# A change to a kernel

A Trainium2 kernel in Tile. Each change is traced through the code before it is run; then its result is given, and at the end why.

## The inputs

From the reference program:

~~~python
kernel_name = 'mk_seq_preln_d2_jaxref_r4_53f6dd'
~~~

The reference program's inputs, by name, type and shape:

~~~text
L0_attn_x: float32 [4, 1024, 256]
L0_attn_ln_w: float32 [256]
L0_attn_ln_b: float32 [256]
L0_attn_Wi: float32 [64, 256]
L0_attn_bi: float32 [64]
L0_attn_Wf: float32 [64, 256]
L0_attn_bf: float32 [64]
L0_attn_Wz: float32 [64, 256]
L0_attn_bz: float32 [64]
L0_attn_Wo: float32 [64, 256]
L0_attn_bo: float32 [64]
L0_attn_Wp: float32 [256, 64]
L0_attn_bp: float32 [256]
L0_ffn_w12: float32 [8, 1024, 256]
L0_ffn_w3: float32 [8, 256, 512]
L0_ffn_gate_w: float32 [8, 256]
L1_attn_Q: float32 [64, 256, 16]
L1_attn_K: float32 [64, 256, 16]
L1_attn_V: float32 [64, 256, 16]
L1_attn_W: float32 [256, 64, 16]
L1_ffn_gate_w: bfloat16 [32, 256]
L1_ffn_bias: float32 [32]
L1_ffn_W1: bfloat16 [32, 256, 128]
L1_ffn_W3: bfloat16 [32, 256, 128]
L1_ffn_W2: bfloat16 [32, 128, 256]
L1_ffn_sw1: bfloat16 [128, 256]
L1_ffn_sw3: bfloat16 [128, 256]
L1_ffn_sw2: bfloat16 [256, 128]
~~~

## The kernel

This version passes the check below. Parts that the changes do not touch are left out, as marked.

~~~python
from contextlib import ExitStack
import concourse.bass as bass
import concourse.tile as tile
from concourse import mybir
from concourse._compat import with_exitstack
from concourse.masks import make_identity
F32 = mybir.dt.float32
BF16 = mybir.dt.bfloat16
I32 = mybir.dt.int32
AF = mybir.ActivationFunctionType
ALU = mybir.AluOpType
AX = mybir.AxisListType
PSUM = bass.MemoryType.PSUM
DRAM = bass.MemoryType.DRAM
P = 128
B, S, D = 4, 1024, 256
NC_ = D // P
NT = S // P
TT = B * NT
EPS = 1e-5
N0 = 64
E0, H0, K0 = 8, 512, 2
QROWS = B * S + P
NQ_A = -(-(B * S - E0 * (P - 1)) // P)
NQ_1 = (B * S + E0 * (P - 1)) // P
NQT = (B * S * K0 + E0 * (P - 1)) // P
NH, DH = 16, 64
# ... lines 28 to 35 stand in the diff
def block_kernel(
    ctx: ExitStack,
    tc: tile.TileContext,
    x_in,
    ln_wb,
    w_gates,
# ... lines 42 to 56 left out
    s_w1,
    s_w3,
    s_w2,
    out,
):
    nc = tc.nc
    const = ctx.enter_context(tc.tile_pool(name="const", bufs=1))
    xres = ctx.enter_context(tc.tile_pool(name="xres", bufs=1))
# ... lines 65 to 74 stand in the diff
            for b in (2 * pr, 2 * pr + 1):
                half = slice(hf * NT // 2, (hf + 1) * NT // 2)
                nc.sync.dma_start(out=x[b][:, half, :D], in_=x_view[b][:, half, :])
    ident = const.tile([P, P], F32, name="ident")
# ... lines 79 to 84 stand in the diff
        nc.vector.reciprocal(r, r)
        return r
    def ln_stats(pool, b, name):
        mv = pool.tile([P, NT, 2], F32, name=f"mv_{name}", tag="ln_mv")
        for i in range(NT):
            st = pool.tile([P, 6], F32, name=f"st_{name}_{i}", tag="ln_st")
            nc.vector.bn_stats(st, x[b][:, i, :D])
            nc.vector.bn_aggr(mv[:, i, :], st)
        return mv, rstd(pool, mv[:, :, 1], name)
    def normalized_T(pool, ps_pool, ps_tag, b, mv, r, name, evacuate, keep=None, bufs=None):
        for g in range(NT // 4):
            pts = [
                ps_pool.tile([P, 512], F32, name=f"pt_{name}_{g}_{c}", tag=ps_tag)
                for c in range(NC_)
            ]
            for q in range(4):
                i = 4 * g + q
                xn = pool.tile([P, D], F32, name=f"xn_{name}_{i}", tag="ln_xn", bufs=bufs)
                nc.vector.tensor_scalar(
                    xn, x[b][:, i, :D], mv[:, i, 0:1], r[:, i : i + 1], ALU.subtract, ALU.mult
                )
                if keep is not None:
                    keep(i, xn)
                for c in range(NC_):
                    nc.tensor.transpose(
                        pts[c][:, q * P : (q + 1) * P], xn[:, c * P : (c + 1) * P], ident
                    )
# ... lines 112 to 126 stand in the diff
        mid = ph.enter_context(tc.tile_pool(name="l2_mid", bufs=2))
        sm = ph.enter_context(tc.tile_pool(name="l2_small", bufs=2))
        ps_t = ph.enter_context(tc.tile_pool(name="l2_pst", bufs=2, space=PSUM))
        ps_h = ph.enter_context(tc.tile_pool(name="l2_psh", bufs=1, space=PSUM))
        ps_y = ph.enter_context(tc.tile_pool(name="l2_psy", bufs=1, space=PSUM))
        mixer = ExitStack()
        ps_g = mixer.enter_context(tc.tile_pool(name="l1_psg", bufs=2, space=PSUM))
        big = mixer.enter_context(tc.tile_pool(name="l1_big", bufs=1))
        NU = NT
        HT0 = NT // 2
        HS = S // 2
# ... lines 138 to 147 left out
        nc.scalar.dma_start(out=bp_t, in_=b_p.partition_broadcast(P))
        gate0_t = wff.tile([P, NC_, E0], F32, name="gate0_t")
        nc.scalar.dma_start(out=gate0_t, in_=gate0)
        w12_t = wff.tile([P, E0, NC_, 2 * H0], F32, name="w12_t")
        w3_t = wff.tile([P, E0, H0 // P, D], F32, name="w3_t")
        for e in range(E0):
            nc.sync.dma_start(out=w12_t[:, e], in_=w12[e])
# ... lines 155 to 168 stand in the diff
        def iota_f(name, n, step, base, channel):
            ti = rt.tile([P, n], I32, name=f"{name}_i", tag=f"iota_{n}")
            nc.gpsimd.iota(ti, pattern=[[step, n]], base=base, channel_multiplier=channel)
            tf = rt.tile([P, n], F32, name=name)
            nc.gpsimd.tensor_copy(tf, ti)
            return tf
        base1 = iota_f("base1", E0, QROWS, 1, 0)
        whole = iota_f("whole", B * S // P, P, 0, 0)
        tile_no = iota_f("tile_no", NQT, 1, 0, 0)
        expert_no = iota_f("expert_no", E0, 1, 0, 0)
        lane = iota_f("lane", E0, 0, -1, 1)
        runs = {}
        slots = rt.tile([P, TT, E0], F32, name="slots0")
        chosen = rt.tile([P, K0, TT], F32, name="chosen")
        prob = keep0.tile([P, K0, TT], F32, name="prob0")
# ... lines 184 to 195 stand in the diff
                in_=src, in_offset=None,
            ).ins
            for before in sent[-LAG + 1 :]:
                tc.declare_no_dep(i, before, reason="different rows")
            if len(sent) >= LAG:
                wait_for(i, sent[-LAG].name, "lag")
            sent.append(i)
        def stats(u, name):
            pr, hf = units0[u]
# ... lines 205 to 211 stand in the diff
            for par in range(2):
                r = sm.tile([P, HT0], F32, name=f"r_{name}_{par}", tag="r", bufs=4)
                nc.scalar.activation(r, var[par], AF.Sqrt, bias=eps_t)
                nc.vector.reciprocal(out[par], r)
        def transposed(u, name, evacuate):
            tiles = tiles_of(u)
            for par in range(2):
                xns = []
# ... lines 220 to 226 stand in the diff
                for c in range(NC_):
                    pt = ps_t.tile([P, HS], F32, name=f"pt_{name}_{par}_{c}", tag="t")
                    for q in range(HT0):
                        nc.tensor.transpose(
                            pt[:, q * P : (q + 1) * P], xns[q][:, c * P : (c + 1) * P], ident
                        )
                    evacuate(c, par, pt)
        carry = {}
        def tiles_of(u):
            pr, hf = units0[u]
            return [(2 * pr + par, hf * HT0 + q) for par in range(2) for q in range(HT0)]
        def l1_unit(u):
            pr, hf = units0[u]
            nm = f"l1_{u}"
            var = stats(u, nm)
            r1 = [sm.tile([P, HT0], F32, name=f"r1_{u}_{par}", tag=f"r1_{par}") for par in range(2)]
# ... lines 243 to 250 left out
            xT = xtp.tile([P, 2, NC_, HS], F32, name=f"l1_xT{u}", tag="xT")
# ... lines 252 to 320 left out
        def l2_route(u):
# ... lines 322 to 325 left out
            xT = xtp.tile([P, 2, NC_, HS], F32, name=f"l2_xT{u}", tag="xT")
# ... lines 327 to 338 left out
            top = sm.tile([P, NU, 8], F32, name=f"top_{u}", tag="top")
            rep = sm.tile([P, NU, 2 * E0], F32, name=f"rep_{u}", tag="rep")
# ... lines 341 to 347 left out
            t0 = u * NU
            ts = slice(t0, t0 + NU)
            run = sm.tile([P, NU + 1, E0], F32, name=f"run_{u}", tag="run")
# ... lines 351 to 357 left out
            pp = ps_t.tile([P, NU, E0], F32, name=f"pos_{u}", tag="t")
            nc.tensor.matmul(pp, lower, msk, start=True, stop=False)
            nc.tensor.matmul(pp, ones, run[:, :NU, :], start=False, stop=True)
            slot = slots[:, ts, :]
            nc.vector.tensor_add(slot, pp, base1.unsqueeze(1).to_broadcast([P, NU, E0]))
            nc.vector.tensor_mul(slot, slot, msk)
            srt = sm.tile([P, NU, 8], F32, name=f"srt_{u}", tag="srt")
            for n in range(NU):
                nc.vector.max(srt[:, n, :], slot[:, n, :])
            for k in range(K0):
                nc.vector.tensor_scalar(row[:, k, ts], srt[:, :, k], 1.0, None, ALU.subtract)
# ... lines 369 to 375 stand in the diff
            nc.vector.tensor_mul(pr, pr, msk)
            den = sm.tile([P, NU], F32, name=f"den_{u}", tag="den")
            nc.vector.tensor_reduce(den, pr, AX.X, ALU.add)
            nc.vector.reciprocal(den, den)
            nc.vector.tensor_mul(pr, pr, den.unsqueeze(2).to_broadcast([P, NU, E0]))
            for k in range(K0):
                pk = sm.tile([P, NU, E0], F32, name=f"pk_{u}_{k}", tag="pk")
                nc.vector.tensor_tensor(
                    pk, slot, srt[:, :, k : k + 1].to_broadcast([P, NU, E0]), ALU.is_equal
                )
                nc.vector.tensor_mul(pk, pk, pr)
                nc.vector.tensor_reduce(prob[:, k, ts], pk, AX.X, ALU.add)
        def l2_lengths(u, name):
            pn = ps_t.tile([P, E0], F32, name=f"pn_{name}", tag="t")
            nc.tensor.matmul(pn, ones, runs[u][:, NU, :], start=True, stop=True)
            return pn
# ... lines 392 to 398 stand in the diff
            )
            cnt = rt.tile([P, E0], F32, name=f"cnt_{name}")
            nc.vector.tensor_reduce(cnt, more, AX.X, ALU.add)
            return cnt
        def l2_cum(cnt, name):
            n = cnt.shape[-1]
            cum = rt.tile([P, n], F32, name=f"cum_{name}")
            nc.vector.tensor_tensor_scan(cum, ones[:, :n], cnt, 0.0, ALU.mult, ALU.add)
            return cum
        def l2_shift(cum, cnt, start, base, name):
            sh = rt.tile([P, E0], F32, name=f"shift_{name}")
# ... lines 410 to 483 left out
        def l2_load(t, src, n):
            xg = mid.tile([P, D + 2], F32, name=f"xg0_{t}", tag="xg", bufs=5)
# ... lines 486 to 492 left out
            for before in sent[n - LAG : n]:
                wait_for(i, before.name, "rows of the queue")
# ... lines 495 to 502 left out
            xgT = mid.tile([P, NC_, P], F32, name=f"xgT0_{t}", tag="xgT", bufs=3)
            nc.vector.tensor_copy(xgT, pt)
            return xgT
        pace = [None]
# ... lines 507 to 511 left out
            ph1 = ps_h.tile([P, H0], F32, name=f"ph1_{t}", tag="h1")
# ... lines 513 to 520 left out
            hid = mid.tile([P, H0], F32, name=f"hid0_{t}", tag="hid")
# ... lines 522 to 537 left out
            ys = mid.tile([P, D], F32, name=f"ys0_{t}", tag="ys", bufs=4)
# ... lines 539 to 543 left out
        def l2_experts(tiles, behind):
            n = len(tiles)
            xgs = {j: l2_load(j, *tiles[j][1:]) for j in range(AHEAD0)}
            xgTs, hids, hidTs = {}, {}, {}
# ... lines 548 to 550 left out
            for t in range(n + 2):
# ... lines 552 to 555 left out
                if 1 <= t <= n:
                    hidTs[t - 1] = l2_hidden_T(t - 1, hids[t - 1][0])
                if t == T_LATE:
                    mixer.close()
                    late.append(ph.enter_context(tc.tile_pool(name="l2_psl", bufs=2, space=PSUM)))
                bank = ps_y.tile([P, 2, D], F32, name=f"pxy_{t}", tag="y")
                if t >= 2:
                    py = bank[:, 1]
                    if t >= T_LATE:
                        py = late[0].tile([P, D], F32, name=f"py_{t}", tag="py")
                    l2_out(t - 2, hidTs.pop(t - 2), hids.pop(t - 2)[1], py)
# ... lines 567 to 577 stand in the diff
                        ap=back_i[:, k, col + n : col + n + 1], axis=0
                    ),
                ).ins
                if k == 0:
                    wait_for(gather, behind_inst.name, "two gathers a step")
                ygs.append(yg)
            def add():
                for k in range(K0):
                    nc.vector.scalar_tensor_tensor(
                        x[b][:, i, :D], ygs[k], prob[:, k, u * NU + n : u * NU + n + 1],
                        x[b][:, i, :D], ALU.mult, ALU.add,
                    )
            return add
# ... lines 591 to 611 left out
        back1 = l2_back(slice(0, 2 * NU), 2 * NU, [shA, shB1], [done], "1")
# ... lines 613 to 621 left out
        zero = sm.tile([P, D + 2], F32, name="zero1", tag="xn", bufs=4)
# ... lines 623 to 627 left out
        cumB = l2_cum(seg, "B")
        shB2 = l2_shift(cumB[:, E0:], seg[:, E0:], cnt1, NQ_A, "B2")
        half = (NQT - NQ_A) // 2
        listed.append(l2_tiles(cumB, [shB1, shB2], NQ_A, 0, half, "B"))
        listed.append(l2_tiles(cumB, [shB1, shB2], NQ_A, half, NQT - NQ_A - half, "C"))
        back2 = l2_back(slice(2 * NU, 4 * NU), 2 * NU, [shA, shB1, shB2], [done, cnt1], "2")
        first = in_sequence(0)
        adds = {}
        def behind(t):
# ... lines 637 to 647 stand in the diff
            for j in range(exp_i.shape[-1])
        ]
# ... lines 650 to 658 stand in the diff
        mid = ph.enter_context(tc.tile_pool(name="l3_mid", bufs=2))
        ps_s = ph.enter_context(tc.tile_pool(name="l3_pss", bufs=4, space=PSUM))
        ps_t = ph.enter_context(tc.tile_pool(name="l3_pst", bufs=2, space=PSUM))
        ps_a = ph.enter_context(tc.tile_pool(name="l3_psa", bufs=2, space=PSUM))
        NP = NH // 2
        HT = NT // 2
        ident_b = wat.tile([P, P], BF16, name="ident_b")
        nc.vector.tensor_copy(ident_b, ident)
        mask = wat.tile([P, HT * P], F32, name="mask_a")
        nc.gpsimd.memset(mask, 0.0)
        nc.gpsimd.affine_select(
            out=mask[:, 3 * P :], in_=mask[:, 3 * P :], compare_op=ALU.is_ge, fill=-MASKED, base=0,
            pattern=[[-1, P]], channel_multiplier=1,
# ... lines 672 to 674 left out
        nc.gpsimd.iota(sel_i, pattern=[[6, NT], [1, 2], [2, 3]], base=0, channel_multiplier=-1)
# ... lines 676 to 684 left out
        for cols in (slice(0, P), slice(P, NH * DH)):
# ... lines 686 to 733 left out
                    m = sm.tile([P, 2], F32, name=f"nm_{nm}_{i}_{par}", tag="nm", bufs=8)
# ... lines 735 to 819 left out
        paced = []
        GROUPS = [(0, 1), (2, 3), (4,), (5,), (6,), (7,)]
        units = [(b, p, g) for b in range(B) for p in range(NP) for g in range(len(GROUPS))]
        qs, ks, vs, ls, ys, pas, pes, pTs = {}, {}, {}, {}, {}, {}, {}, {}
        def project(b, p, what):
            if what == 0:
                qs[b, p] = l3_project(b, p, xTs[b], "q", wq_t, -1.0 / 256.0)
            elif what == 1:
                ks[b, p] = l3_project(b, p, xTs[b], "k", wk_t, 1.0)
            else:
                vs[b, p] = l3_project_v(b, p, xTs[b])
        for what in range(3):
            project(0, 0, what)
        n = len(units)
# ... lines 834 to 849 stand in the diff
            if 1 <= u <= n:
                b, p, g = units[u - 1]
                pTs[u - 1] = l3_transpose(f"{b}_{p}_{g}", GROUPS[g], pes.pop(u - 1))
            if u >= 2:
                b, p, g = units[u - 2]
                tiles = GROUPS[g]
                hf = tiles[0] // HT
                if tiles[0] % HT == 0:
                    pas[hf] = ps_a.tile([P, 512], F32, name=f"pa_{b}_{p}_{hf}", tag="a")
# ... lines 859 to 1106 stand in the diff
    def chunks(w):
        return w.reshape(NC_, P, -1).transpose(1, 0, 2)
    a = "L0_attn_"
    arrays = {
        "x_in": g[a + "x"],
        "ln_wb": np.stack([g[a + "ln_w"], g[a + "ln_b"]], -1).reshape(NC_, P, 2).transpose(1, 0, 2),
# ... lines 1113 to 1147 left out
~~~

## The check

Each version is built for the chip and then run in the instruction-level simulator with its race detector on. The run must end, and the outputs must be finite and agree with the reference within bounds. A version can fail by a data race, a semaphore race, a deadlock, NaN or inf, wrong values, a read of memory that it has not written, or a refusal by the build. The simulator fills memory that was never written with NaN and refuses most reads of bytes that still belong to an earlier tile. Tile gives a tile its slot at its first write; tiles of one tag take their slots in the order in which the code first writes them, while other ready work may be reordered; a deadlock over slots is found when the kernel is built.

## Change 1, to the kernel above

~~~diff
--- before.py
+++ after.py
@@ -28,8 +28,8 @@
 E1, I1, K1 = 32, 128, 4
 CAP = 2 * (2 * 512) * K1 // E1
 NSLOT = E1 * CAP
-NJ = NSLOT // P
-NTAB = 8
+XP = D + 2 + K1 + 1
+FAR = 1 << 20
 LOWEST = -3.0e38
 MASKED = -1.0e30
 @with_exitstack
@@ -65,10 +65,9 @@
     dram = ctx.enter_context(tc.tile_pool(name="dram", bufs=1, space=DRAM))
     x_view = x_in.rearrange("b (i p) d -> b p i d", p=P)
     out_view = out.rearrange("b (i p) d -> b p i d", p=P)
-    x = [xres.tile([P, NT, D + 2], F32, name=f"x{b}", tag=f"x{b}") for b in range(B)]
+    x = [xres.tile([P, NT, XP], F32, name=f"x{b}", tag=f"x{b}") for b in range(B)]
     xtp = ctx.enter_context(tc.tile_pool(name="xT", bufs=2))
     taken = ExitStack()
-    ygp = taken.enter_context(tc.tile_pool(name="yg0", bufs=4))
     keep0 = taken.enter_context(tc.tile_pool(name="keep0", bufs=1))
     for pr in range(B // 2):
         for hf in range(2):
@@ -79,6 +78,14 @@
     make_identity(nc, ident)
     eps_t = const.tile([P, 1], F32, name="eps_t")
     nc.gpsimd.memset(eps_t, EPS)
+    lower = const.tile([P, P], F32, name="lower0")
+    nc.gpsimd.memset(lower, 1.0)
+    nc.gpsimd.affine_select(
+        out=lower, in_=lower, compare_op=ALU.is_gt, fill=0.0, base=0,
+        pattern=[[1, P]], channel_multiplier=-1,
+    )
+    ones = const.tile([P, P], F32, name="ones0")
+    nc.gpsimd.memset(ones, 1.0)
     def rstd(pool, var, name):
         r = pool.tile([P, NT], F32, name=f"r_{name}", tag="ln_r")
         nc.scalar.activation(r, var, AF.Sqrt, bias=eps_t)
@@ -112,15 +119,21 @@
             for c in range(NC_):
                 evacuate(c, g * 512, pts[c])
     xTs = {}
-    def l3_prepare(b, sm, ps, tag):
+    def l3_prepare(b, sm, ps, tag, bufs):
         nm = f"l3_{b}"
         mv, r = ln_stats(sm, b, nm)
         xT = xtp.tile([P, NC_, S], F32, name=f"l3_xT{b}", tag="xT")
         normalized_T(
             sm, ps, tag, b, mv, r, nm,
-            lambda c, t0, pt: nc.vector.tensor_copy(xT[:, c, t0 : t0 + 512], pt),
+            lambda c, t0, pt: nc.vector.tensor_copy(xT[:, c, t0 : t0 + 512], pt), bufs=bufs,
         )
         return xT
+    def wait_for(i, name, why):
+        tc.add_manual_dep(
+            i, name,
+            mybir.DependencyInfo(mybir.DependencyClass.Sync, mybir.DependencyReason.DATA),
+            reason=why,
+        )
     with ExitStack() as ph:
         wff = ph.enter_context(tc.tile_pool(name="w_ffn", bufs=1))
         rt = ph.enter_context(tc.tile_pool(name="l2_route", bufs=1))
@@ -155,14 +168,6 @@
             nc.sync.dma_start(out=w3_t[:, e], in_=w3[e])
         xe_d = dram.tile([E0 * QROWS + P, D + 2], F32, name="xe_d")
         yq_d = dram.tile([NQT * P, D], F32, name="yq_d")
-        lower = rt.tile([P, P], F32, name="lower0")
-        nc.gpsimd.memset(lower, 1.0)
-        nc.gpsimd.affine_select(
-            out=lower, in_=lower, compare_op=ALU.is_gt, fill=0.0, base=0,
-            pattern=[[1, P]], channel_multiplier=-1,
-        )
-        ones = rt.tile([P, P], F32, name="ones0")
-        nc.gpsimd.memset(ones, 1.0)
         zero = sm.tile([P, D + 2], F32, name="zero0", tag="xn", bufs=4)
         nc.gpsimd.memset(zero, 0.0)
         nc.sync.dma_start(out=xe_d[E0 * QROWS :, :], in_=zero)
@@ -184,12 +189,6 @@
         row = rt.tile([P, K0, TT], I32, name="row0")
         LAG = 8
         sent = []
-        def wait_for(i, name, why):
-            tc.add_manual_dep(
-                i, name,
-                mybir.DependencyInfo(mybir.DependencyClass.Sync, mybir.DependencyReason.DATA),
-                reason=why,
-            )
         def scatter(idx, src):
             i = nc.gpsimd.indirect_dma_start(
                 out=xe_d, out_offset=bass.IndirectOffsetOnAxis(ap=idx, axis=0),
@@ -205,7 +204,7 @@
             for b, i in tiles_of(u):
                 st = sm.tile([P, 6], F32, name=f"st_{name}_{b}_{i}", tag="st", bufs=4)
                 nc.vector.bn_stats(st, x[b][:, i, :D])
-                nc.vector.bn_aggr(x[b][:, i, D:], st)
+                nc.vector.bn_aggr(x[b][:, i, D : D + 2], st)
             half = slice(hf * HT0, (hf + 1) * HT0)
             return [x[2 * pr + par][:, half, D + 1] for par in range(2)]
         def rstd0(var, out, name):
@@ -220,7 +219,7 @@
                 for b, i in tiles[par * HT0 : (par + 1) * HT0]:
                     xn = sm.tile([P, D + 2], F32, name=f"xn_{name}_{b}_{i}", tag="xn", bufs=4)[:, :D]
                     nc.vector.tensor_scalar(
-                        xn, x[b][:, i, :D], x[b][:, i, D : D + 1], x[b][:, i, D + 1 :],
+                        xn, x[b][:, i, :D], x[b][:, i, D : D + 1], x[b][:, i, D + 1 : D + 2],
                         ALU.subtract, ALU.mult,
                     )
                     xns.append(xn)
@@ -369,7 +368,7 @@
                 nc.vector.tensor_copy(chosen[:, k, ts], srt[:, :, k])
             for n, (b, i) in enumerate(tiles):
                 for k in range(K0):
-                    scatter(row[:, k, t0 + n : t0 + n + 1], x[b][:, i, :])
+                    scatter(row[:, k, t0 + n : t0 + n + 1], x[b][:, i, : D + 2])
             pr = sm.tile([P, NU, E0], F32, name=f"pr_{u}", tag="pr")
             nc.vector.tensor_sub(pr, sc[:, :, :E0], top[:, :, 0:1].to_broadcast([P, NU, E0]))
             nc.scalar.activation(pr, pr, AF.Exp)
@@ -392,7 +391,8 @@
         def l2_count(pn, op, name):
             n = 2 * NU + 1 if op == ALU.is_le else 4 * NU
             first = 1 if op == ALU.is_le else 0
-            more = rt.tile([P, E0, n - first], F32, name=f"more_{name}", tag="more")
+            more = sm.tile([P, D + 2], F32, name=f"more_{name}", tag="xn", bufs=4)
+            more = more[:, : E0 * (n - first)].rearrange("p (e n) -> p e n", e=E0)
             nc.vector.tensor_tensor(
                 more, whole[:, first:n].unsqueeze(1).to_broadcast([P, E0, n - first]),
                 pn.unsqueeze(2).to_broadcast([P, E0, n - first]), op,
@@ -567,11 +567,11 @@
                 if t + 2 < n:
                     xgTs[t + 2] = l2_rows_T(t + 2, xgs.pop(t + 2), bank)
                 behind(t)
-        def l2_take(u, n, back_i, col, rows, behind_inst):
+        def l2_take(u, n, back_i, col, rows, behind_inst, pool, tag):
             b, i = tiles_of(u)[n]
             ygs = []
             for k in range(K0):
-                yg = ygp.tile([P, D], F32, name=f"yg0_{u}_{n}_{k}", tag="yg")
+                yg = pool.tile([P, D], F32, name=f"yg0_{u}_{n}_{k}", tag=tag, bufs=4)
                 gather = nc.gpsimd.indirect_dma_start(
                     out=yg, out_offset=None, in_=yq_d[: rows * P, :],
                     in_offset=bass.IndirectOffsetOnAxis(
@@ -637,11 +637,11 @@
             j = t - NQ_1 - 1
             if 0 <= j < len(first):
                 u, n = first[j]
-                adds[j] = l2_take(u, n, back1, u * NU, NQ_1, pace[0])
+                adds[j] = l2_take(u, n, back1, u * NU, NQ_1, pace[0], mid, "yg")
             if 2 <= j < len(first) + 2:
                 adds.pop(j - 2)()
             if j == NT + 4:
-                xTs[0] = l3_prepare(0, sm, ps_t, "t")
+                xTs[0] = l3_prepare(0, sm, ps_t, "t", 2)
         tiles = [
             (exp_i[0:1, j : j + 1], src_i[0:1, j : j + 1], n)
             for (exp_i, src_i), n in zip(listed, (nsent1, len(sent), len(sent)))
@@ -650,9 +650,178 @@
         with tc.manual_schedule(engines={mybir.EngineType.PE}):
             l2_experts(tiles, behind)
         later = [
-            (lambda inst, u=u, n=n: l2_take(u, n, back2, (u - 2) * NU, NQT, inst))
+            (lambda inst, pool, u=u, n=n: l2_take(u, n, back2, (u - 2) * NU, NQT, inst, pool, "ln_xn"))
             for u, n in in_sequence(2)
         ]
+    l4 = ctx.enter_context(tc.tile_pool(name="l4", bufs=1, side="right"))
+    l4s = ctx.enter_context(tc.tile_pool(name="l4_small", bufs=1, side="right"))
+    xs_d = dram.tile([NSLOT, XP], F32, name="xs_d")
+    yt_d = dram.tile([B * S * K1, D], F32, name="yt_d")
+    gate1_t = l4.tile([P, NC_, E1], F32, name="gate1_t")
+    nc.gpsimd.dma_start(out=gate1_t, in_=gate1)
+    sw1_t = l4.tile([P, NC_, I1], F32, name="sw1_t")
+    nc.gpsimd.dma_start(out=sw1_t, in_=s_w1)
+    sw3_t = l4.tile([P, NC_, I1], F32, name="sw3_t")
+    nc.gpsimd.dma_start(out=sw3_t, in_=s_w3)
+    sw2_t = l4.tile([P, D], F32, name="sw2_t")
+    nc.gpsimd.dma_start(out=sw2_t, in_=s_w2)
+    bias1_t = l4.tile([P, E1], F32, name="bias1_t")
+    nc.sync.dma_start(out=bias1_t, in_=bias1.partition_broadcast(P))
+    def l4_iota(name, n, step, base, channel):
+        ti = l4s.tile([P, n], I32, name=f"{name}_i", tag=f"iota{n}")
+        nc.gpsimd.iota(ti, pattern=[[step, n]], base=base, channel_multiplier=channel)
+        tf = l4.tile([P, n], F32, name=name)
+        nc.vector.tensor_copy(tf, ti)
+        return tf
+    slot1 = l4_iota("slot1", E1, CAP, 1, 0)
+    slot_no = l4_iota("slot_no", NSLOT // P, P, 1, 1)
+    choice = l4_iota("choice", K1, 1, -FAR, 0)
+    tok4 = l4_iota("tok4", TT, K1 * P, 0, K1)
+    for b in range(B):
+        nc.vector.tensor_copy(x[b][:, :, XP - 1], tok4[:, b * NT : (b + 1) * NT])
+    zeros1 = l4s.tile([P, 512], F32, name="zeros1", tag="shid", bufs=2)[:, :XP]
+    nc.gpsimd.memset(zeros1, 0.0)
+    xs_rows = xs_d.rearrange("(g p j) w -> g p j w", p=P, j=8)
+    for g in range(NSLOT // (8 * P)):
+        nc.sync.dma_start(out=xs_rows[g], in_=zeros1.unsqueeze(1).to_broadcast([P, 8, XP]))
+    yt_rows = yt_d.rearrange("(t p k) d -> t p k d", p=P, k=K1)
+    for t in range(TT):
+        nc.sync.dma_start(out=yt_rows[t], in_=zeros1[:, :D].unsqueeze(1).to_broadcast([P, K1, D]))
+    gates1 = l4.tile([P, TT, K1], F32, name="gates1")
+    class Scatters:
+        LAG = 8
+        def __init__(self, out, bound):
+            self.out, self.bound, self.sent = out, bound, []
+        def __call__(self, idx, src):
+            i = nc.gpsimd.indirect_dma_start(
+                out=self.out, out_offset=bass.IndirectOffsetOnAxis(ap=idx, axis=0),
+                in_=src, in_offset=None, bounds_check=self.bound, oob_is_err=False,
+            ).ins
+            for before in self.sent[-self.LAG + 1 :]:
+                tc.declare_no_dep(i, before, reason="different rows")
+            if len(self.sent) >= self.LAG:
+                wait_for(i, self.sent[-self.LAG].name, "lag")
+            self.sent.append(i)
+        def wait(self, i):
+            for before in self.sent[-self.LAG :]:
+                wait_for(i, before.name, "rows")
+    to_slots = Scatters(xs_d, NSLOT - 1)
+    to_tokens = Scatters(yt_d, B * S * K1 - 1)
+    runs1 = []
+    hid1 = {}
+    def l4_route(b, h, sm, ps, tag):
+        nm = f"l4_{b}_{h}"
+        HT = NT // 2
+        half = slice(h * HT, (h + 1) * HT)
+        for i in range(h * HT, (h + 1) * HT):
+            st = l4s.tile([P, 6], F32, name=f"st_{nm}_{i}", tag="st1")
+            nc.vector.bn_stats(st, x[b][:, i, :D])
+            nc.vector.bn_aggr(x[b][:, i, D : D + 2], st)
+        r = l4s.tile([P, HT], F32, name=f"r_{nm}", tag="r1")
+        nc.scalar.activation(r, x[b][:, half, D + 1], AF.Sqrt, bias=eps_t)
+        nc.vector.reciprocal(x[b][:, half, D + 1], r)
+        pts = [ps.tile([P, 512], F32, name=f"pt_{nm}_{c}", tag=tag) for c in range(NC_)]
+        for i in range(h * HT, (h + 1) * HT):
+            xn = sm.tile([P, D], F32, name=f"xn_{nm}_{i}", tag="ln_xn", bufs=4)
+            nc.vector.tensor_scalar(
+                xn, x[b][:, i, :D], x[b][:, i, D : D + 1], x[b][:, i, D + 1 : D + 2],
+                ALU.subtract, ALU.mult,
+            )
+            for c in range(NC_):
+                q = i % HT
+                nc.tensor.transpose(
+                    pts[c][:, q * P : (q + 1) * P], xn[:, c * P : (c + 1) * P], ident
+                )
+        xT = l4s.tile([P, NC_, 512], F32, name=f"xT_{nm}", tag="xT1")
+        for c in range(NC_):
+            nc.scalar.copy(xT[:, c, :], pts[c])
+        pl = ps.tile([P, HT, E1], F32, name=f"pl_{nm}", tag=tag)
+        for q in range(HT):
+            for c in range(NC_):
+                nc.tensor.matmul(
+                    pl[:, q, :], xT[:, c, q * P : (q + 1) * P], gate1_t[:, c, :],
+                    start=(c == 0), stop=(c == NC_ - 1),
+                )
+        score = l4s.tile([P, HT, E1], F32, name=f"score_{nm}", tag="score")
+        nc.scalar.activation(score, pl, AF.Sigmoid)
+        selx = l4s.tile([P, HT, E1 + 8], F32, name=f"selx_{nm}", tag="selx")
+        nc.vector.memset(selx[:, :, E1:], LOWEST)
+        nc.vector.tensor_add(
+            selx[:, :, :E1], score, bias1_t.unsqueeze(1).to_broadcast([P, HT, E1])
+        )
+        top = l4s.tile([P, HT, 8], F32, name=f"top_{nm}", tag="top1")
+        for q in range(HT):
+            nc.vector.max(top[:, q, :], selx[:, q, :E1])
+        nc.vector.memset(top[:, :, K1:], LOWEST)
+        rep = l4s.tile([P, HT, E1 + 8], F32, name=f"rep_{nm}", tag="rep1")
+        for q in range(HT):
+            nc.vector.match_replace(rep[:, q, :], top[:, q, :], selx[:, q, :], LOWEST)
+        mask = l4s.tile([P, HT, E1], F32, name=f"mask_{nm}", tag="mask1")
+        nc.vector.tensor_scalar(mask, rep[:, :, :E1], LOWEST, None, ALU.is_equal)
+        run = l4s.tile([P, HT + 1, E1], F32, name=f"run_{nm}", tag="run1")
+        if runs1:
+            nc.vector.tensor_copy(run[:, 0, :], runs1[-1][:, HT, :])
+        else:
+            nc.vector.memset(run[:, 0, :], 0.0)
+        runs1.append(run)
+        for q in range(HT):
+            nc.vector.tensor_add(run[:, q + 1, :], run[:, q, :], mask[:, q, :])
+        pp = ps.tile([P, HT, E1], F32, name=f"pos_{nm}", tag=tag)
+        nc.tensor.matmul(pp, lower, mask, start=True, stop=False)
+        nc.tensor.matmul(pp, ones, run[:, :HT, :], start=False, stop=True)
+        slot = l4s.tile([P, HT, E1], F32, name=f"slot_{nm}", tag="slot1")
+        nc.vector.tensor_add(slot, pp, slot1.unsqueeze(1).to_broadcast([P, HT, E1]))
+        free = l4s.tile([P, HT, E1], F32, name=f"free_{nm}", tag="free1")
+        nc.vector.scalar_tensor_tensor(free, pp, float(CAP), mask, ALU.is_lt, ALU.mult)
+        nc.vector.tensor_mul(slot, slot, free)
+        srt = l4s.tile([P, HT, 8], F32, name=f"srt_{nm}", tag="srt1")
+        for q in range(HT):
+            nc.vector.max(srt[:, q, :], slot[:, q, :])
+        srt = srt[:, :, :K1]
+        nc.vector.tensor_copy(x[b][:, half, D + 2 : D + 2 + K1], srt)
+        none = l4s.tile([P, HT, K1], F32, name=f"none_{nm}", tag="none1")
+        nc.vector.tensor_scalar(none, srt, 0.0, float(NSLOT + 1), ALU.is_equal, ALU.mult)
+        nc.vector.tensor_add(none, none, srt)
+        row = l4s.tile([P, HT, K1], I32, name=f"row_{nm}", tag="row1")
+        nc.vector.tensor_scalar(row, none, 1.0, None, ALU.subtract)
+        for q in range(HT):
+            for k in range(K1):
+                to_slots(row[:, q, k : k + 1], x[b][:, h * HT + q, :XP])
+        gsum = l4s.tile([P, HT], F32, name=f"gsum_{nm}", tag="gsum1")
+        nc.vector.tensor_mul(score, score, mask)
+        nc.vector.tensor_reduce(gsum, score, AX.X, ALU.add)
+        nc.vector.tensor_scalar_max(gsum, gsum, 1e-12)
+        nc.vector.reciprocal(gsum, gsum)
+        nc.vector.tensor_mul(score, score, gsum.unsqueeze(2).to_broadcast([P, HT, E1]))
+        for k in range(K1):
+            eq = l4s.tile([P, HT, E1], F32, name=f"eq_{nm}_{k}", tag="eq1")
+            nc.vector.tensor_tensor(
+                eq, slot, srt[:, :, k : k + 1].to_broadcast([P, HT, E1]), ALU.is_equal
+            )
+            nc.vector.tensor_mul(eq, eq, score)
+            nc.vector.tensor_reduce(
+                gates1[:, b * NT + h * HT : b * NT + (h + 1) * HT, k], eq, AX.X, ALU.add
+            )
+        p1 = ps.tile([P, 512], F32, name=f"s1_{nm}", tag=tag)
+        p3 = ps.tile([P, 512], F32, name=f"s3_{nm}", tag=tag)
+        for w, pt in ((sw1_t, p1), (sw3_t, p3)):
+            for c in range(NC_):
+                nc.tensor.matmul(pt, w[:, c, :], xT[:, c, :], start=(c == 0), stop=(c == NC_ - 1))
+        hid = l4s.tile([P, 512], F32, name=f"sh_{nm}", tag="shid", bufs=2)
+        nc.scalar.activation(hid, p1, AF.Silu)
+        nc.vector.tensor_mul(hid, hid, p3)
+        hid1[b, h] = hid
+    def l4_shared(b, h, ps, tag):
+        hid = hid1.pop((b, h))
+        for th in range(2):
+            py = ps.tile([P, 2, D], F32, name=f"sy_{b}_{h}_{th}", tag=tag)
+            for tq in range(2):
+                t = 2 * th + tq
+                nc.tensor.matmul(
+                    py[:, tq, :], hid[:, t * P : (t + 1) * P], sw2_t, start=True, stop=True
+                )
+            i = h * (NT // 2) + 2 * th
+            nc.vector.tensor_add(x[b][:, i : i + 2, :D], py, x[b][:, i : i + 2, :D])
     with ExitStack() as ph:
         wat = ph.enter_context(tc.tile_pool(name="w_att", bufs=1))
         sm = ph.enter_context(tc.tile_pool(name="l3_small", bufs=3))
@@ -834,16 +1003,20 @@
         added = []
         for u in range(n + 2):
             if 1 <= u <= len(later):
-                added.append(later[u - 1](paced[-1]))
+                added.append(later[u - 1](paced[-1], sm))
             if 3 <= u < len(later) + 3:
                 added.pop(0)()
             if u < n:
                 b, p, g = units[u]
+                if b > 0 and p == 0 and g in (2, 4):
+                    l4_route(b - 1, g // 2 - 1, sm, ps_t, "t")
+                if b > 0 and p == 4 and g in (0, 2):
+                    l4_shared(b - 1, g // 2, ps_s, "s")
                 if g == 0:
                     ls[b, p] = sm.tile([P, NT, 2, 2], F32, name=f"l_{b}_{p}", tag="l")
                 pes[u] = l3_scores(f"{b}_{p}", GROUPS[g], qs[b, p], ks[b, p], ls[b, p])
                 if p == NP - 2 and g == 0 and b + 1 < B:
-                    xTs[b + 1] = l3_prepare(b + 1, sm, ps_t, "t")
+                    xTs[b + 1] = l3_prepare(b + 1, sm, ps_t, "t", 4)
                 nb, np_ = divmod(b * NP + p + 1, NP)
                 if 2 <= g <= 4 and nb < B:
                     project(nb, np_, g - 2)
@@ -859,248 +1032,118 @@
                 l3_values(tiles, pTs.pop(u - 2), vs[b, p], pas[hf])
                 if tiles[-1] % HT == HT - 1:
                     if hf == 0:
-                        ys[b, p] = mid.tile([P, S], F32, name=f"y_{b}_{p}", tag="y", bufs=NP + 2)
+                        ys[b, p] = mid.tile([P, S], F32, name=f"y_{b}_{p}", tag="y", bufs=NP)
                     nc.scalar.copy(ys[b, p][:, hf * 512 : (hf + 1) * 512], pas[hf])
                 if g == len(GROUPS) - 1:
                     y = ys[b, p]
                     l3_norm(f"{b}_{p}", ls[b, p], [y[:, :512], y[:, 512:]])
                     if p == NP - 1:
                         l3_out(b, [ys[b, pp] for pp in range(NP)])
+                        if b == B - 1:
+                            for h in range(2):
+                                l4_route(b, h, sm, ps_t, "t")
     taken.close()
     with ExitStack() as ph:
-        wmo = ph.enter_context(tc.tile_pool(name="w_moe", bufs=1))
-        one = ph.enter_context(tc.tile_pool(name="l4_one", bufs=1))
-        sm = ph.enter_context(tc.tile_pool(name="l4_small", bufs=3))
+        wmo = ph.enter_context(tc.tile_pool(name="w_moe", bufs=3))
         mid = ph.enter_context(tc.tile_pool(name="l4_mid", bufs=2))
         ps_t = ph.enter_context(tc.tile_pool(name="l4_pst", bufs=2, space=PSUM))
         ps_h = ph.enter_context(tc.tile_pool(name="l4_psh", bufs=2, space=PSUM))
         ps_y = ph.enter_context(tc.tile_pool(name="l4_psy", bufs=2, space=PSUM))
-        gate1_t = wmo.tile([P, NC_, E1], F32, name="gate1_t")
-        nc.gpsimd.dma_start(out=gate1_t, in_=gate1)
-        sw1_t = wmo.tile([P, NC_, I1], F32, name="sw1_t")
-        nc.gpsimd.dma_start(out=sw1_t, in_=s_w1)
-        sw3_t = wmo.tile([P, NC_, I1], F32, name="sw3_t")
-        nc.gpsimd.dma_start(out=sw3_t, in_=s_w3)
-        sw2_t = wmo.tile([P, D], F32, name="sw2_t")
-        nc.gpsimd.dma_start(out=sw2_t, in_=s_w2)
-        bias1_t = wmo.tile([P, E1], F32, name="bias1_t")
-        nc.sync.dma_start(out=bias1_t, in_=bias1.partition_broadcast(P))
         def l4_weights(g):
             es = slice(8 * g, 8 * g + 8)
             tiles = []
             for nm, src, shape in (
                 ("w1", e_w1, [P, 8, NC_, I1]), ("w3", e_w3, [P, 8, NC_, I1]), ("w2", e_w2, [P, 8, D])
             ):
-                w = wmo.tile(shape, F32, name=f"{nm}_g{g}", tag=f"{nm}_g", bufs=3)
+                w = wmo.tile(shape, F32, name=f"{nm}_g{g}", tag=f"{nm}_g")
                 nc.gpsimd.dma_start(out=w, in_=src[:, es])
                 tiles.append(w)
             return tiles
         ew = {g: l4_weights(g) for g in range(3)}
-        lower = wmo.tile([P, P], F32, name="lower")
-        nc.gpsimd.memset(lower, 1.0)
-        nc.gpsimd.affine_select(
-            out=lower, in_=lower, compare_op=ALU.is_gt, fill=0.0, base=0,
-            pattern=[[1, P]], channel_multiplier=-1,
-        )
-        ones = wmo.tile([P, P], F32, name="ones")
-        nc.gpsimd.memset(ones, 1.0)
-        eid_i = wmo.tile([P, E1], I32, name="eid_i")
-        nc.gpsimd.iota(eid_i, pattern=[[2, E1]], base=1, channel_multiplier=0)
-        eid = wmo.tile([P, E1], F32, name="eid")
-        nc.vector.tensor_copy(eid, eid_i)
-        tok_i = wmo.tile([P, TT], I32, name="tok_i")
-        nc.gpsimd.iota(tok_i, pattern=[[P, TT]], base=0, channel_multiplier=1)
-        xl_d = dram.tile([B * S, D], F32, name="xl_d")
-        ye_d = dram.tile([NSLOT + 1, D], F32, name="ye_d")
-        tabs = [dram.tile([NSLOT, 2], F32, name=f"tab{k}") for k in range(NTAB)]
-        zero = wmo.tile([P, 2 * NJ], F32, name="zero")
-        nc.vector.memset(zero, 0.0)
-        for tb in tabs:
-            nc.sync.dma_start(out=tb.rearrange("(p j) w -> p (j w)", p=P), in_=zero)
-        zrow = wmo.tile([1, D], F32, name="zrow")
-        nc.vector.memset(zrow, 0.0)
-        nc.sync.dma_start(out=ye_d[NSLOT : NSLOT + 1, :], in_=zrow)
-        xl_view = xl_d.rearrange("(i p) d -> p i d", p=P)
-        score = one.tile([P, TT, E1], F32, name="score")
-        selx = one.tile([P, TT, E1 + 8], F32, name="selx")
-        nc.vector.memset(selx[:, :, E1:], LOWEST)
-        top4 = one.tile([P, TT, 8], F32, name="top4")
-        mask = one.tile([P, TT, E1], F32, name="mask")
-        for b in range(B):
-            nm = f"l4_{b}"
-            mv, r = ln_stats(sm, b, nm)
-            xT = xtp.tile([P, NC_, S], F32, name=f"l4_xT{b}", tag="xT")
-            normalized_T(
-                sm, ps_t, "t", b, mv, r, nm,
-                lambda c, t0, pt, xT=xT: nc.vector.tensor_copy(xT[:, c, t0 : t0 + 512], pt),
-                keep=lambda i, xn, b=b: nc.sync.dma_start(out=xl_view[:, b * NT + i, :], in_=xn),
+        xs_view = xs_d.rearrange("(e c p) w -> e p c w", c=CAP // P, p=P)
+        def l4_load(e):
+            xg = mid.tile([P, 2, XP], F32, name=f"xg_{e}", tag="xg", bufs=4)
+            to_slots.wait(nc.sync.dma_start(out=xg, in_=xs_view[e]).ins)
+            return xg
+        def l4_rows_T(e, xg):
+            for s in range(2):
+                nc.vector.tensor_scalar(
+                    xg[:, s, :D], xg[:, s, :D], xg[:, s, D : D + 1], xg[:, s, D + 1 : D + 2],
+                    ALU.subtract, ALU.mult,
+                )
+            eq = mid.tile([P, 2, K1], F32, name=f"heq_{e}", tag="heq")
+            nc.vector.tensor_tensor(
+                eq, xg[:, :, D + 2 : D + 2 + K1],
+                slot_no[:, 2 * e : 2 * e + 2].unsqueeze(2).to_broadcast([P, 2, K1]), ALU.is_equal,
             )
-            pl = ps_t.tile([P, NT, E1], F32, name=f"pl_{b}", tag="t")
-            for i in range(NT):
-                for c in range(NC_):
-                    nc.tensor.matmul(
-                        pl[:, i, :], xT[:, c, i * P : (i + 1) * P], gate1_t[:, c, :],
-                        start=(c == 0), stop=(c == NC_ - 1),
-                    )
-            ts = slice(b * NT, (b + 1) * NT)
-            nc.scalar.activation(score[:, ts, :], pl, AF.Sigmoid)
-            nc.vector.tensor_add(
-                selx[:, ts, :E1], score[:, ts, :], bias1_t.unsqueeze(1).to_broadcast([P, NT, E1])
-            )
-            rep = mid.tile([P, NT, E1 + 8], F32, name=f"l4_rep{b}", tag="rep")
-            for i in range(NT):
-                nc.vector.max(top4[:, b * NT + i, :], selx[:, b * NT + i, :E1])
-            nc.vector.memset(top4[:, ts, K1:], LOWEST)
-            for i in range(NT):
-                t = b * NT + i
-                nc.vector.match_replace(rep[:, i, :], top4[:, t, :], selx[:, t, :], LOWEST)
-            nc.vector.tensor_scalar(mask[:, ts, :], rep[:, :, :E1], LOWEST, None, ALU.is_equal)
-            for blk in range(2):
-                cols = slice(blk * 512, blk * 512 + 512)
-                p1 = ps_h.tile([P, 512], F32, name=f"s1_{b}_{blk}", tag="h1")
-                p3 = ps_h.tile([P, 512], F32, name=f"s3_{b}_{blk}", tag="h3")
-                for w, pt in ((sw1_t, p1), (sw3_t, p3)):
-                    for c in range(NC_):
-                        nc.tensor.matmul(
-                            pt, w[:, c, :], xT[:, c, cols], start=(c == 0), stop=(c == NC_ - 1)
-                        )
-                hid = mid.tile([P, 512], F32, name=f"sh_{b}_{blk}", tag="shid")
-                nc.scalar.activation(hid, p1, AF.Silu)
-                nc.vector.tensor_mul(hid, hid, p3)
-                for th in range(2):
-                    py = ps_y.tile([P, 2, D], F32, name=f"sy_{b}_{blk}_{th}", tag="y")
-                    for tq in range(2):
-                        t = 2 * th + tq
-                        nc.tensor.matmul(
-                            py[:, tq, :], hid[:, t * P : (t + 1) * P], sw2_t, start=True, stop=True
-                        )
-                    i = blk * 4 + 2 * th
-                    nc.vector.tensor_add(x[b][:, i : i + 2, :D], py, x[b][:, i : i + 2, :D])
-        gate = one.tile([P, TT, E1], F32, name="gate")
-        nc.vector.tensor_mul(gate, score, mask)
-        gsum = one.tile([P, TT], F32, name="gsum")
-        nc.vector.tensor_reduce(gsum, gate, AX.X, ALU.add)
-        nc.vector.tensor_scalar_max(gsum, gsum, 1e-12)
-        nc.vector.reciprocal(gsum, gsum)
-        nc.vector.tensor_mul(gate, gate, gsum.unsqueeze(2).to_broadcast([P, TT, E1]))
-        run = one.tile([P, TT, E1], F32, name="run")
-        nc.vector.memset(run[:, 0, :], 0.0)
-        for t in range(TT - 1):
-            nc.vector.tensor_add(run[:, t + 1, :], run[:, t, :], mask[:, t, :])
-        slot = one.tile([P, TT, E1], F32, name="slot")
-        hi = one.tile([P, TT, E1], F32, name="hi")
-        for hf in range(2):
-            ts = slice(hf * 16, hf * 16 + 16)
-            pp = ps_h.tile([P, 16, E1], F32, name=f"pos_{hf}", tag="h1")
-            nc.tensor.matmul(pp, lower, mask[:, ts, :], start=True, stop=False)
-            nc.tensor.matmul(pp, ones, run[:, ts, :], start=False, stop=True)
-            nc.vector.tensor_copy(slot[:, ts, :], pp)
-        nc.vector.scalar_tensor_tensor(mask, slot, float(CAP), mask, ALU.is_lt, ALU.mult)
-        nc.vector.tensor_scalar(hi, slot, float(P), float(1 - P * NJ), ALU.is_ge, ALU.mult)
-        nc.vector.scalar_tensor_tensor(slot, slot, float(NJ), hi, ALU.mult, ALU.add)
-        nc.vector.tensor_add(slot, slot, eid.unsqueeze(1).to_broadcast([P, TT, E1]))
-        nc.vector.tensor_mul(slot, slot, mask)
-        srt = one.tile([P, TT, 8], F32, name="srt")
-        for t in range(TT):
-            nc.vector.max(srt[:, t, :], slot[:, t, :])
-        pack = one.tile([P, TT, K1, 2], F32, name="pack")
-        nc.vector.tensor_copy(pack[:, :, :, 0], tok_i.unsqueeze(2).to_broadcast([P, TT, K1]))
-        for g in range(8):
-            ts = slice(4 * g, 4 * g + 4)
-            for k in range(K1):
-                eq = sm.tile([P, 4, E1], F32, name=f"eq_{g}_{k}", tag="eq")
-                nc.vector.tensor_tensor(
-                    eq, slot[:, ts, :], srt[:, ts, k : k + 1].to_broadcast([P, 4, E1]), ALU.is_equal
-                )
-                nc.vector.tensor_mul(eq, eq, gate[:, ts, :])
-                nc.vector.tensor_reduce(pack[:, ts, k, 1], eq, AX.X, ALU.add)
-        none = one.tile([P, TT, K1], F32, name="none")
-        nc.vector.tensor_scalar(none, srt[:, :, :K1], 0.0, float(NSLOT + 1), ALU.is_equal, ALU.mult)
-        nc.vector.tensor_add(none, none, srt[:, :, :K1])
-        row = one.tile([P, TT, K1], I32, name="row")
-        nc.vector.tensor_scalar(row, none, 1.0, None, ALU.subtract)
-        for t in range(TT):
-            for k in range(K1):
-                tb = tabs[(t % 2) * K1 + k]
-                nc.gpsimd.indirect_dma_start(
-                    out=tb,
-                    out_offset=bass.IndirectOffsetOnAxis(ap=row[:, t, k : k + 1], axis=0),
-                    in_=pack[:, t, k, :],
-                    in_offset=None,
-                    bounds_check=NSLOT - 1,
-                    oob_is_err=False,
-                )
-        tab_s = one.tile([P, NTAB, 2 * NJ], F32, name="tab_s")
-        for n, tb in enumerate(tabs):
-            nc.sync.dma_start(out=tab_s[:, n, :], in_=tb.rearrange("(p j) w -> p (j w)", p=P))
-        info = one.tile([P, NJ, 2], F32, name="info")
-        nc.vector.tensor_reduce(
-            info.rearrange("p j w -> p (j w)"), tab_s.rearrange("p n f -> p f n"), AX.X, ALU.add
-        )
-        tok = one.tile([P, NJ], I32, name="tok")
-        nc.vector.tensor_copy(tok, info[:, :, 0])
-        ye_view = ye_d[:NSLOT, :].rearrange("(p j) d -> p j d", p=P)
-        def l4_gather(e):
-            xg = mid.tile([P, 2, D], F32, name=f"xg_{e}", tag="xg", bufs=4)
-            for c in range(2):
-                nc.gpsimd.indirect_dma_start(
-                    out=xg[:, c, :],
-                    out_offset=None,
-                    in_=xl_d,
-                    in_offset=bass.IndirectOffsetOnAxis(ap=tok[:, 2 * e + c : 2 * e + c + 1], axis=0),
-                )
-            return xg
-        def l4_expert(e, xg):
-            w1g, w3g, w2g = ew[e // 8]
-            eg = e % 8
-            xgT = mid.tile([P, NC_, CAP], F32, name=f"xgT_{e}", tag="xgT")
+            nc.vector.tensor_mul(eq, eq, choice.unsqueeze(1).to_broadcast([P, 2, K1]))
+            to = mid.tile([P, 2], F32, name=f"to_{e}", tag="to")
+            nc.vector.tensor_reduce(to, eq, AX.X, ALU.add)
+            to_i = mid.tile([P, 2], I32, name=f"to_i_{e}", tag="to_i", bufs=4)
+            nc.vector.scalar_tensor_tensor(to_i, to, float(FAR), xg[:, :, XP - 1], ALU.add, ALU.add)
             pt = ps_t.tile([P, NC_, CAP], F32, name=f"ptg_{e}", tag="t")
             for c in range(NC_):
                 for s in range(2):
                     nc.tensor.transpose(
                         pt[:, c, s * P : (s + 1) * P], xg[:, s, c * P : (c + 1) * P], ident
                     )
-            nc.vector.tensor_copy(xgT, pt)
+            xgT = mid.tile([P, NC_, CAP], F32, name=f"xgT_{e}", tag="xgT")
+            nc.scalar.copy(xgT, pt)
+            return xgT, to_i
+        def l4_hidden(e, xgT):
+            w1g, w3g, _ = ew[e // 8]
             p1 = ps_h.tile([P, CAP], F32, name=f"e1_{e}", tag="h1")
             p3 = ps_h.tile([P, CAP], F32, name=f"e3_{e}", tag="h3")
             for w, pq in ((w1g, p1), (w3g, p3)):
                 for c in range(NC_):
                     nc.tensor.matmul(
-                        pq, w[:, eg, c, :], xgT[:, c, :], start=(c == 0), stop=(c == NC_ - 1)
+                        pq, w[:, e % 8, c, :], xgT[:, c, :], start=(c == 0), stop=(c == NC_ - 1)
                     )
             hid = mid.tile([P, CAP], F32, name=f"eh_{e}", tag="ehid")
             nc.scalar.activation(hid, p1, AF.Silu)
             nc.vector.tensor_mul(hid, hid, p3)
+            return hid
+        def l4_out(e, hid, to_i):
             py = ps_y.tile([P, 2, D], F32, name=f"ey_{e}", tag="y")
-            ys = mid.tile([P, 2, D], F32, name=f"ys_{e}", tag="ys")
             for s in range(2):
                 nc.tensor.matmul(
-                    py[:, s, :], hid[:, s * P : (s + 1) * P], w2g[:, eg, :], start=True, stop=True
-                )
-                nc.scalar.mul(ys[:, s, :], py[:, s, :], info[:, 2 * e + s, 1:2])
-            nc.sync.dma_start(out=ye_view[:, 2 * e : 2 * e + 2, :], in_=ys)
+                    py[:, s, :], hid[:, s * P : (s + 1) * P], ew[e // 8][2][:, e % 8, :],
+                    start=True, stop=True,
+                )
+            ys = mid.tile([P, 2, D], F32, name=f"ys_{e}", tag="ys", bufs=4)
+            nc.scalar.copy(ys, py)
+            for s in range(2):
+                to_tokens(to_i[:, s : s + 1], ys[:, s, :])
         AHEAD = 3
-        xgs = {e: l4_gather(e) for e in range(AHEAD)}
-        for e in range(E1):
+        xgs = {e: l4_load(e) for e in range(AHEAD)}
+        rows = {0: l4_rows_T(0, xgs.pop(0))}
+        hids = {}
+        for e in range(E1 + 1):
             if e + AHEAD < E1:
-                xgs[e + AHEAD] = l4_gather(e + AHEAD)
-            l4_expert(e, xgs.pop(e))
+                xgs[e + AHEAD] = l4_load(e + AHEAD)
+            if e < E1:
+                xgT, to_i = rows.pop(e)
+                hids[e] = l4_hidden(e, xgT), to_i
+            if e + 1 < E1:
+                rows[e + 1] = l4_rows_T(e + 1, xgs.pop(e + 1))
+            if e >= 1:
+                l4_out(e - 1, *hids.pop(e - 1))
             if e % 8 == 7 and e // 8 + 3 < E1 // 8:
                 ew[e // 8 + 3] = l4_weights(e // 8 + 3)
+        for h in range(2):
+            l4_shared(B - 1, h, ps_y, "y")
         for t in range(TT):
             b, i = divmod(t, NT)
-            yg = mid.tile([P, K1, D], F32, name=f"yg_{t}", tag="yg", bufs=3)
+            yg = mid.tile([P, K1, D], F32, name=f"yg_{t}", tag="yg", bufs=4)
+            to_tokens.wait(
+                nc.sync.dma_start(out=yg, in_=yt_rows[t]).ins
+            )
             for k in range(K1):
-                nc.gpsimd.indirect_dma_start(
-                    out=yg[:, k, :],
-                    out_offset=None,
-                    in_=ye_d,
-                    in_offset=bass.IndirectOffsetOnAxis(ap=row[:, t, k : k + 1], axis=0),
-                )
-            nc.vector.tensor_add(yg[:, 0:2, :], yg[:, 0:2, :], yg[:, 2:4, :])
-            nc.vector.tensor_add(yg[:, 0, :], yg[:, 0, :], yg[:, 1, :])
-            nc.vector.tensor_add(x[b][:, i, :D], x[b][:, i, :D], yg[:, 0, :])
-            nc.sync.dma_start(out=out_view[b][:, i, :], in_=x[b][:, i, :D])
+                nc.vector.scalar_tensor_tensor(
+                    x[b][:, i, :D], yg[:, k, :], gates1[:, t, k : k + 1], x[b][:, i, :D],
+                    ALU.mult, ALU.add,
+                )
+            nc.scalar.dma_start(out=out_view[b][:, i, :], in_=x[b][:, i, :D])
 def _layout(inputs):
     import numpy as np
     g = {k: np.asarray(v) for k, v in inputs.items()}
~~~

### Trace

1. Hunks in order.
- Constants: `XP = D + 2 + K1 + 1` = 263, `FAR` = 2^20; `NJ` and `NTAB` go.
- `x[b]` widens from 258 to 263 columns; pool `ygp` goes.
- `lower`, `ones` and `wait_for` move to kernel scope; `l3_prepare` gains `bufs`.
- Layer 1 and 2 slices of `x` are pinned to `D : D + 2` and `: D + 2`.
- `more` moves to `sm`, tag "xn", bufs 4.
- `l2_take` takes pool and tag: `mid`/"yg" in layer 2, the l3 `sm`/"ln_xn" in layer 3, bufs 4.
- New right-side pools `l4` and `l4_small`, DRAM `xs_d` and `yt_d`, `Scatters`, `l4_route`, `l4_shared`.
- The attention loop calls `l4_route` and `l4_shared`; tag "y" drops to `bufs=NP`.
- The layer 4 expert phase is rewritten around `xs_d` and `yt_d`.

2. `more`. For `is_le`, n − first = 16, 128 columns; otherwise 32, 256 columns. Both fit in 258. It is read at once by the `tensor_reduce`, so its "xn" slot frees.

3. Tag "ln_xn" in the l3 `sm`. `l2_take`, `l4_route` and the in-loop `l3_prepare` all state bufs 4. The layer 2 call with bufs 2 uses the l2 `sm`, another pool. At u=1 the gathers take slots 0 and 1, at u=2 slots 2 and 3. At u=3 the take is traced before `added.pop(0)`, but the add for u=1 needs only its own two tiles, `prob` and `x[b]`, so it frees them. `later` has 16 entries and ends at u=18; `l3_prepare(1)` comes at u=36.

4. Tag "y" with 8 slots. `ys[b,0..7]` fill all 8. `l3_out(b)` is traced at u=48b+49 and `ys[b+1,0]` is first written at unit g=1, u=48b+51. The release comes first, so this closes.

5. Tag "run1". `l4s` has `bufs=1` and `run = l4s.tile(..., tag="run1")` states no bufs, so the tag has one slot of 5·32·4 = 640 bytes. Calls run as follows.
- u=50 (b=1, p=0, g=2): `l4_route(0, 0)`. `runs1` is empty, so `memset(run[:, 0, :], 0.0)` takes the slot for `run_l4_0_0`.
- u=52 (g=4): `l4_route(0, 1)`. The first write of `run_l4_0_1` is `nc.vector.tensor_copy(run[:, 0, :], runs1[-1][:, HT, :])`.
Can that copy get a slot? It needs the one slot for its output. The slot's release depends on all accessors of `run_l4_0_0`, and this copy is one of them, as it reads row 4. The instruction waits on a release that waits on the instruction. No reordering helps, since a single instruction holds both ends. The chain repeats for all seven later calls. The l2 `run` lives in a pool of `bufs=2`, where old and new tiles coexist; `l4s` gives one. This is a slot deadlock, found when the kernel is built, on every schedule.

6. Other one-slot tags in `l4s`. `st1`, `r1`, `xT1`, `score`, `selx`, `top1`, `rep1`, `mask1`, `slot1`, `free1`, `srt1`, `none1`, `row1`, `gsum1` and `eq1` are each read only inside their own call. `row1` frees when its 16 scatters complete. The tag string "slot1" is in `l4s`, while the constant `slot1` is in `l4`. `slot1_i` and `tok4_i` share "iota32", and the first is copied out before the second is written.

7. Tag "shid", 2 slots. `zeros1` takes slot 0 and is read by 8 + 32 DMAs. `hid(0,0)` takes slot 1 and `hid(0,1)` takes slot 0 once those DMAs finish. `l4_shared(0, ·)` at p=4 of b=1 reads both before the b=2 routes. The routes of b=2 fall in b=3, p=0, are consumed at p=4, and leave both slots free for the final two routes.

8. PSUM tag "t", 2 banks, inside `l4_route`. `pts[0]` and `pts[1]` hold both; the two `scalar.copy` lines free them. `pl` (512 bytes) frees at the Sigmoid, `pp` after `slot` and `free`. `p1` frees at Silu and `p3` at the multiply, which needs only `hid`. In `pl` each group q finishes c=0,1 before the next `start`; the Trainium skill's page "PSUM — Partial Sum Buffer" states that such a start clears bits and leaves data. Each Vector op has at most one PSUM input. What `l3_transpose` holds on "t" across steps is in lines left out.

9. SBUF at the layer 2 peak. `x` grows by 4·8·5·4 = 640 bytes, `ygp` (4 KiB) becomes "yg" in `mid`, and "more" (1 KiB) leaves `rt`. In layer 3, `l4` and `l4s` add about 18 KiB, offset by 8 KiB from "y" and 3 KiB net from `ygp` against one more "ln_xn" slot. The attention tiles are left out, so no total can be formed. An overflow would be a refusal and stays possible.

10. First reads. Columns 258 to 262 of `x`: column 262 is written from `tok4` for every b, and 258:262 from `srt` before `to_slots` reads `:XP`. Layer 2 scatters read only `: D + 2`. `xs_d` (8192 rows, 8 groups of 1024) and `yt_d` (16384 rows) are zero-filled in full.

11. Index arithmetic. CAP = 256. The slot value is e·256 + 1 + position, and `row` is that minus 1; a dropped choice gives 8192, past `bounds_check` 8191. `xs_view[e]` row (c, p) is e·256 + c·128 + p, and `slot_no[p, 2e+c]` = 128(2e+c) + 1 + p matches. For a match k, `to` = k − FAR, so `to_i` = k + 4(128t + p), the row order of `yt_rows`. An empty row gives 2^20, out of bounds. A dropped choice has `srt` = 0 and a spurious gate, multiplied by a zero row of `yt_d`.

12. Ordering. `l4_shared` adds into `x[b]` after the scatters read it, which Tile tracks on the tile. Scatter n is freed only from the previous 7 and waits on n−8; `wait` covers the last 8, and the chain covers the rest. The zero fills keep their tracked dependency.

13. Weighing. Step 5 is certain on every schedule and arises at build: the carry copy reads the only "run1" slot while needing it for its own output. An SBUF overflow (step 9) is only possible and cannot be summed from the printed lines. The forecast is a deadlock over slots reported by the build.

Verdict before the run: it deadlocks (chance of passing: 4 in 100).

### Result

The version deadlocked.

~~~text
DeadlockException: Deadlock detected!
Tile run_l4_0_1_8846 (needed by I-8847, InstTensorCopy from kernel.py::763) is waiting for a slot of tag 'run1' of pool 'l4_small' (bufs=1); all of that tag's slots are held by run_l4_0_0_8558.
Tile xn_l3_2_4_11186 (needed by I-11187, InstTensorScalarPtr from kernel.py::110) is waiting for a slot of tag 'ln_xn' of pool 'l3_small' (bufs=4); all of that tag's slots are held by xn_l3_2_0_11166, xn_l3_2_1_11170, xn_l3_2_2_11174, xn_l3_2_3_11178.
Tile selx_l4_1_1_12545 (needed by I-12546, InstMemset from kernel.py::748) is waiting for a slot of tag 'selx' of pool 'l4_small' (bufs=1); all of that tag's slots are held by selx_l4_1_0_12257.
Tile ps_1_4_4_1_0_10457 (needed by I-10458, InstMatmult from kernel.py::893) is waiting for a slot of tag 's' of pool 'l3_pss' (bufs=4); all of that tag's slots are held by ps_1_4_4_0_0_10453, ps_1_4_4_0_1_10455, sy_0_1_0_10445, sy_0_1_1_10449.
If the tiles on a line above must be live at the same time, raise bufs= for their tag or give some of them another tag.
  line 1187, in kernel: with tile.TileContext(nc) as tc:
~~~

## Trying a fix

Step 5 of the trace found this fault: `run_l4_0_1_8846` is needed by I-8847, the carry copy that reads `runs1[-1]`, while `run_l4_0_0_8558` holds the only `run1` slot (bufs=1). The carry needs two slots, old and new.

~~~diff
--- before.py
+++ after.py
@@ -759,5 +759,5 @@
         mask = l4s.tile([P, HT, E1], F32, name=f"mask_{nm}", tag="mask1")
         nc.vector.tensor_scalar(mask, rep[:, :, :E1], LOWEST, None, ALU.is_equal)
-        run = l4s.tile([P, HT + 1, E1], F32, name=f"run_{nm}", tag="run1")
+        run = l4s.tile([P, HT + 1, E1], F32, name=f"run_{nm}", tag="run1", bufs=2)
         if runs1:
             nc.vector.tensor_copy(run[:, 0, :], runs1[-1][:, HT, :])
~~~

With two slots each carry copy writes beside the tile it reads, and the older slot frees before the next call. The waits on `selx`, `ln_xn` and `s` likely follow from the blocked routing, through `score`, PSUM tag `t` and the scatters. The second slot costs 640 bytes per partition, which the unprinted totals may not allow. A race or wrong value in the new expert phase, never reached so far, is the other risk. A pass is more likely than not. Chance of passing: 77 in 100.

The patched version passed the check.

The run confirms that a second "run1" slot clears the build and that the whole check passes; the patched version was not run on a chip. The patch cures the fault for the check and gives up only 640 bytes per partition. Another place to mend is the carry itself: row 4 could go into a small tile of its own. How the other three waits arose stays an inference, since attention lines are left out.

## Why change 1 failed

A slot is released only after every accessor of its holder, so a tile whose first write reads the previous tile of its tag needs two slots. This comes from the code and from the message.

Before the change, layer 4 kept one tile, `run = one.tile([P, TT, E1], F32, name="run")`, for all 32 token tiles, and carried counts from row to row inside it. No copy between two `run` tiles existed in that layer.

On a chip. The build stops while the instructions are being ordered, so no program exists and nothing reaches a chip.

The trace in hindsight. Step 5 decided it, naming the copy and the tag that the message reports.

Step 8 left the "t" holdings of `l3_transpose` to left-out lines, and step 9 could form no SBUF total. The patched version settles both doubts for this check: the space fits, the extra slot included, and "t" does not deadlock. Its pass also agrees with the index arithmetic of step 11.

To carry over. When each new tile of a tag takes over state from the one before, check whether its first write reads that previous tile; if so, the tag needs at least two slots, and a pool with `bufs=1` gives one unless the `tile()` call says otherwise.
